# A change to a kernel

A Trainium2 kernel in Tile. Each change is traced through the code before it is run; then its result is given, and at the end why.

## The kernel

This version passes the check below.

~~~python
import math
from contextlib import ExitStack
import concourse.bass as bass
import concourse.tile as tile
from concourse import bass_isa, mybir
from concourse.masks import make_identity
from concourse._compat import with_exitstack
F32 = mybir.dt.float32
AF = mybir.ActivationFunctionType
ALU = mybir.AluOpType
AX = mybir.AxisListType
PSUM = bass.MemoryType.PSUM
DRAM = bass.MemoryType.DRAM
P = 128
TB = 512
NQ = TB // P
EPS_LN = 1e-5
EPS_SM = 1e-15
@with_exitstack
def two_cross_attentions(
    ctx: ExitStack,
    tc: tile.TileContext,
    x: bass.AP,
    xT: bass.AP,
    cT: bass.AP,
    maskT: bass.AP,
    wq0: bass.AP,
    bq0: bass.AP,
    wk0: bass.AP,
    bk0: bass.AP,
    wv0: bass.AP,
    bv0: bass.AP,
    wo0: bass.AP,
    bo0: bass.AP,
    g0: bass.AP,
    b0: bass.AP,
    g0c: bass.AP,
    b0c: bass.AP,
    wq1: bass.AP,
    wk1: bass.AP,
    wv1: bass.AP,
    wo1: bass.AP,
    bo1: bass.AP,
    g1: bass.AP,
    b1: bass.AP,
    out: bass.AP,
):
    nc = tc.nc
    B, S, D = x.shape
    K = maskT.shape[1]
    E = wq0.shape[1]
    H = 16
    DK = E // H
    HD = D // H
    assert K == P and DK == 64 and HD == 32
    ND = D // P
    NE = E // P
    NG = H // 4
    SPB = S // TB
    NB = B * SPB
    scaling = 1.0 / math.sqrt(HD)
    def where(t):
        return t // SPB, (t % SPB) * TB
    ctx.enter_context(tc.manual_schedule(engines={mybir.EngineType.PE}))
    const = ctx.enter_context(tc.tile_pool(name="const", bufs=1))
    dram = ctx.enter_context(tc.tile_pool(name="dram", bufs=1, space=DRAM))
    mpool = ctx.enter_context(tc.tile_pool(name="mpool", bufs=2))
    sp = ctx.enter_context(tc.tile_pool(name="sp", bufs=6))
    p_sc = ctx.enter_context(tc.tile_pool(name="p_sc", bufs=1, space=PSUM))
    p_mm = ctx.enter_context(tc.tile_pool(name="p_mm", bufs=2, space=PSUM))
    p_av = ctx.enter_context(tc.tile_pool(name="p_av", bufs=2, space=PSUM))
    ident = const.tile([P, P], F32, tag="ident", name="ident")
    make_identity(nc, ident)
    eps_sm = const.tile([P, 1], F32, tag="eps", name="eps_sm")
    nc.vector.memset(eps_sm, EPS_SM)
    mhalf = const.tile([P, 1], F32, tag="mhalf", name="mhalf")
    nc.vector.memset(mhalf, -0.5)
    ones = const.tile([P, 32], F32, tag="ones", name="ones")
    nc.vector.memset(ones, 1.0)
    gmax = const.tile([P, NB * NE], F32, tag="gmax", name="gmax")
    nM = const.tile([P, 1], F32, tag="nM", name="nM")
    v0 = const.tile([P, B, E], F32, tag="v0", name="v0")
    k1 = const.tile([P, NG, B * K], F32, tag="k1", name="k1")
    v1 = const.tile([P, B, D], F32, tag="v1", name="v1")
    bq1 = const.tile([P, NG], F32, tag="bq1", name="bq1")
    def weights(pool, w, name, tag=None):
        n, m = w.shape
        sb = pool.tile([P, n // P, m], F32, tag=tag or name, name=name)
        nc.sync.dma_start(sb, w.rearrange("(c p) m -> p c m", p=P))
        return sb
    def columns(pool, v, name):
        sb = pool.tile(list(v.shape), F32, tag=name, name=name)
        nc.sync.dma_start(sb, v)
        return sb
    def row(pool, v, name):
        sb = pool.tile([P, v.shape[1]], F32, tag=name, name=name)
        nc.sync.dma_start(sb, v.partition_broadcast(P).rearrange("p o m -> p (o m)"))
        return sb
    def load_mask(t):
        b, q0 = where(t)
        m = mpool.tile([P, TB], F32, tag="mask", name=f"mask_{t}")
        nc.gpsimd.dma_start(m, maskT[b, :, q0 : q0 + TB])
        return m
    scores = {
        (t, e): dram.tile([P, 2 * TB], F32, tag=f"s_{t}_{e}", name=f"s_{t}_{e}")
        for t in range(NB)
        for e in range(NE)
    }
    fetched = {}
    def fetch(t, e):
        s = sp.tile([P, 2, TB], F32, tag="s", name=f"sl_{t}_{e}")
        nc.sync.dma_start(s.rearrange("p j q -> p (j q)"), scores[t, e])
        fetched[t, e] = s
    with tc.tile_pool(name="w1", bufs=1) as w1, tc.tile_pool(name="a2", bufs=2) as a2, tc.tile_pool(
        name="a4", bufs=4
    ) as a4:
        cTs = weights(w1, cT, "cT")
        wk0s = weights(w1, wk0, "wk0", tag="wkv0")
        bk0s = columns(w1, bk0, "bk0")
        bq0s = columns(w1, bq0, "bq0")
        wq0s = weights(w1, wq0, "wq0")
        def load_x(t):
            b, q0 = where(t)
            xt = a2.tile([P, ND, TB], F32, tag="xt", name=f"xt_{t}")
            nc.sync.dma_start(xt, xT[b, :, q0 : q0 + TB].rearrange("(c p) q -> p c q", p=P))
            return xt
        loaded = {t: (load_x(t), load_mask(t)) for t in range(2)}
        k0 = w1.tile([P, NE, B * K], F32, tag="k0", name="k0")
        for e in range(NE):
            ps = p_mm.tile([P, TB], F32, tag="mm", name=f"psk0_{e}")
            for c in range(ND):
                nc.tensor.matmul(
                    ps[:, : B * K], wk0s[:, c, e * P : (e + 1) * P], cTs[:, c, :],
                    start=(c == 0), stop=(c == ND - 1),
                )
            nc.vector.tensor_scalar_add(k0[:, e, :], ps[:, : B * K], bk0s[:, e : e + 1])
        wv0s = weights(w1, wv0, "wv0", tag="wkv0")
        bv0s = row(w1, bv0, "bv0")
        wk1s = weights(w1, wk1, "wk1")
        wv1s = weights(w1, wv1, "wv1")
        wo0s = weights(const, wo0, "wo0")
        wq1s = weights(const, wq1, "wq1")
        wo1s = weights(const, wo1, "wo1")
        bo0s, g0s, b0s = row(const, bo0, "bo0"), row(const, g0, "g0"), row(const, b0, "b0")
        bo1s, g1s, b1s = row(w1, bo1, "bo1"), row(const, g1, "g1"), row(const, b1, "b1")
        g0cs, b0cs = columns(w1, g0c, "g0c"), columns(w1, b0c, "b0c")
        def queries(t, e):
            xt = loaded[t][0]
            pool, tag = (p_mm, "mm") if e % 2 == 0 else (p_av, "av")
            ps = pool.tile([P, TB], F32, tag=tag, name=f"psq0_{t}_{e}")
            for c in range(ND):
                nc.tensor.matmul(
                    ps, wq0s[:, c, e * P : (e + 1) * P], xt[:, c, :],
                    start=(c == 0), stop=(c == ND - 1),
                )
            q = a4.tile([P, TB], F32, tag="q", name=f"q0_{t}_{e}")
            nc.scalar.activation(q, ps, AF.Identity, bias=bq0s[:, e : e + 1])
            return q
        def masked_scores(t, e0, qs):
            b, _ = where(t)
            mask = loaded[t][1]
            st = p_sc.tile([P, 2, 2, TB], F32, tag="sc", name=f"st_{t}_{e0}")
            for n, q in enumerate(qs):
                for j in range(2):
                    rows = slice(j * DK, (j + 1) * DK)
                    nc.tensor.matmul(
                        st[:, n, j, :], k0[rows, e0 + n, b * K : (b + 1) * K], q[rows, :],
                        start=True, stop=True,
                    )
            for n in range(2):
                sm = a4.tile([P, 2, TB], F32, tag="sm", name=f"sm_{t}_{e0 + n}")
                i = t * NE + e0 + n
                nc.vector.tensor_tensor_reduce(
                    out=sm, in0=st[:, n], in1=mask.unsqueeze(1).to_broadcast([P, 2, TB]),
                    scale=1.0, scalar=-3.4028234e38, op0=ALU.mult, op1=ALU.max,
                    accum_out=gmax[:, i : i + 1],
                )
                nc.sync.dma_start(scores[t, e0 + n], sm.rearrange("p j q -> p (j q)"))
        held = None
        for t in range(NB):
            if t not in loaded:
                loaded[t] = (load_x(t), load_mask(t))
            for e in range(0, NE, 2):
                qs = [queries(t, e), queries(t, e + 1)]
                if held is not None:
                    masked_scores(*held)
                held = (t, e, qs)
        masked_scores(*held)
        top = a2.tile([P, 1], F32, tag="top", name="top")
        nc.vector.tensor_reduce(top, gmax, AX.X, ALU.max)
        whole = a2.tile([P, 1], F32, tag="top", name="whole")
        nc.gpsimd.partition_all_reduce(whole, top, P, bass_isa.ReduceOp.max)
        nc.vector.tensor_scalar_mul(nM, whole, -1.0)
        for b in range(B):
            for n in range(E // TB):
                ps = p_mm.tile([P, TB], F32, tag="mm", name=f"psv0_{b}_{n}")
                for c in range(ND):
                    nc.tensor.matmul(
                        ps, cTs[:, c, b * K : (b + 1) * K], wv0s[:, c, n * TB : (n + 1) * TB],
                        start=(c == 0), stop=(c == ND - 1),
                    )
                nc.vector.tensor_tensor(
                    v0[:, b, n * TB : (n + 1) * TB], ps, bv0s[:, n * TB : (n + 1) * TB], ALU.add
                )
        for b in range(B):
            ps = p_av.tile([P, TB], F32, tag="av", name=f"psv1_{b}")
            for c in range(ND):
                nc.tensor.matmul(
                    ps, cTs[:, c, b * K : (b + 1) * K], wv1s[:, c, :],
                    start=(c == 0), stop=(c == ND - 1),
                )
            nc.scalar.copy(v1[:, b, :], ps)
        for g in range(NG):
            ps = p_mm.tile([P, TB], F32, tag="mm", name=f"psk1_{g}")
            for c in range(ND):
                nc.tensor.matmul(
                    ps[:, : B * K], wk1s[:, c, g * P : (g + 1) * P], cTs[:, c, :],
                    start=(c == 0), stop=(c == ND - 1),
                )
            nc.scalar.copy(k1[:, g, :], ps[:, : B * K])
        ps = p_av.tile([P, TB], F32, tag="av", name="psbq1")
        for g in range(NG):
            for c in range(ND):
                nc.tensor.matmul(
                    ps[:, g : g + 1], wq1s[:, c, g * P : (g + 1) * P], b0cs[:, c : c + 1],
                    start=(c == 0), stop=(c == ND - 1),
                )
        nc.vector.tensor_copy(bq1, ps[:, :NG])
        for c in range(ND):
            nc.vector.tensor_scalar_mul(wq1s[:, c, :], wq1s[:, c, :], g0cs[:, c : c + 1])
        nc.gpsimd.tensor_tensor(b0s, b0s, bo1s, ALU.add)
    two = ctx.enter_context(tc.tile_pool(name="two", bufs=2, reuse_waits="tile"))
    one = ctx.enter_context(tc.tile_pool(name="one", bufs=1, reuse_waits="tile"))
    up = ctx.enter_context(tc.tile_pool(name="up", bufs=6, reuse_waits="tile"))
    eight = ctx.enter_context(tc.tile_pool(name="eight", bufs=8, reuse_waits="tile"))
    small = ctx.enter_context(tc.tile_pool(name="small", bufs=6, reuse_waits="tile"))
    sel = one.tile([P, NG, K], F32, tag="sel", name="sel")
    for g in range(NG):
        for r in range(4):
            rows = slice(32 * r, 32 * (r + 1))
            nc.vector.tensor_scalar(
                sel[rows, g, :], ident[rows, 32 * r + g : 32 * r + g + 1].to_broadcast([32, K]),
                -1.0, None, ALU.mult,
            )
    tops = [one.tile([P, NQ, P], F32, tag=f"tops{n}", name=f"tops{n}") for n in range(2)]
    for n in range(2):
        nc.gpsimd.memset(tops[n], 0.0)
    probs0, uTs, masks = {}, {}, {}
    def front0(t, e):
        if e == 0:
            masks[t] = load_mask(t)
        if (t, e) not in fetched:
            fetch(t, e)
        s = fetched.pop((t, e))
        nc.scalar.activation(s, s, AF.Exp, bias=nM)
        engine = nc.vector if t == 0 and e % 2 else nc.gpsimd
        engine.tensor_tensor(s, s, masks[t].unsqueeze(1).to_broadcast([P, 2, TB]), ALU.mult)
        probs0[t, e] = s
    def attend0(t, g):
        b, _ = where(t)
        p = [probs0[t, 2 * g + j // 2][:, j % 2, :] for j in range(4)]
        ps = p_av.tile([P, TB], F32, tag="av", name=f"den0_{t}_{g}")
        for j in range(4):
            nc.tensor.matmul(ps[32 * j : 32 * (j + 1), :], ones, p[j], start=True, stop=True)
        den = two.tile([P, TB], F32, tag="den", name=f"dens0_{t}_{g}")
        nc.scalar.activation(den, ps, AF.Identity, bias=eps_sm)
        nc.vector.reciprocal(den, den)
        u = up.tile([P, 2, TB], F32, tag="uT", name=f"uT_{t}_{g}")
        for half in range(2):
            ps = p_av.tile([P, TB], F32, tag="av", name=f"u0_{t}_{g}_{half}")
            for j in range(4):
                d = (4 * g + j) * DK + half * 32
                nc.tensor.matmul(
                    ps[32 * j : 32 * (j + 1), :], v0[:, b, d : d + 32], p[j], start=True, stop=True
                )
            nc.scalar.copy(u[:, half, :], ps)
            nc.gpsimd.tensor_tensor(u[:, half, :], u[:, half, :], den, ALU.mult)
        uTs[t, g] = u
    def statistics(z, name):
        bn = small.tile([P, 6], F32, tag="bn", name=f"bn{name}")
        nc.vector.bn_stats(bn, z)
        mv = small.tile([P, 2], F32, tag="mv", name=f"mv{name}")
        nc.vector.bn_aggr(mv, bn)
        rstd = small.tile([P, 1], F32, tag="rstd", name=f"rstd{name}")
        nc.vector.tensor_scalar_add(rstd, mv[:, 1:2], EPS_LN)
        nc.gpsimd.tensor_tensor(rstd, rstd, mhalf, ALU.pow)
        shift = small.tile([P, 1], F32, tag="shift", name=f"shift{name}")
        nc.vector.scalar_tensor_tensor(shift, mv[:, 0:1], -1.0, rstd, ALU.mult, ALU.mult)
        return rstd, shift
    zs, ys, open0 = {}, {}, {}
    def project0(t, i, half):
        b, q0 = where(t)
        if half == 0:
            xb = eight.tile([P, D], F32, tag="z", name=f"z_{t}_{i}")
            nc.sync.dma_start(xb, x[b, q0 + i * P : q0 + (i + 1) * P, :])
            nc.gpsimd.tensor_tensor(xb, xb, bo0s, ALU.add)
            open0[t, i] = xb, p_mm.tile([P, D], F32, tag="mm", name=f"pso0_{t}_{i}")
        xb, ps = open0[t, i]
        for n in range(4 * half, 4 * half + 4):
            nc.tensor.matmul(
                ps, uTs[t, n // 2][:, n % 2, i * P : (i + 1) * P], wo0s[:, n, :],
                start=(n == 0), stop=(n == NE - 1),
            )
        if half == 0:
            return
        nc.vector.tensor_tensor(xb, ps, xb, ALU.add)
        rstd, shift = statistics(xb, f"0_{t}_{i}")
        nc.scalar.activation(xb, xb, AF.Identity, bias=shift, scale=rstd)
        y = eight.tile([P, D], F32, tag="y", name=f"y_{t}_{i}")
        nc.gpsimd.tensor_tensor(y, xb, g0s, ALU.mult)
        nc.gpsimd.tensor_tensor(y, y, b0s, ALU.add)
        zs[t, i], ys[t, i] = xb, y
    yTs, q1s = {}, {}
    def turn(t, i):
        if i == 0:
            yTs[t] = one.tile([P, ND, TB], F32, tag="yT", name=f"yT_{t}")
        z = zs.pop((t, i))
        tr = p_mm.tile([P, ND, P], F32, tag="mm", name=f"tr_{t}_{i}")
        for c in range(ND):
            nc.tensor.transpose(tr[:, c, :], z[:, c * P : (c + 1) * P], ident)
        nc.scalar.copy(yTs[t][:, :, i * P : (i + 1) * P], tr)
    def queries1(t, g):
        if g == 0:
            q1s[t] = one.tile([P, NG, TB], F32, tag="q1", name=f"q1_{t}")
        ps = p_mm.tile([P, TB], F32, tag="mm", name=f"psq1_{t}_{g}")
        for c in range(ND):
            nc.tensor.matmul(
                ps, wq1s[:, c, g * P : (g + 1) * P], yTs[t][:, c, :],
                start=(c == 0), stop=(c == ND - 1),
            )
        nc.scalar.activation(q1s[t][:, g, :], ps, AF.Identity, bias=bq1[:, g : g + 1])
    def maxima(t, g):
        b, _ = where(t)
        ps = p_sc.tile([P, 4, NQ, K], F32, tag="sc", name=f"mx_{t}_{g}")
        for i in range(NQ):
            for r in range(4):
                rows = slice(32 * r, 32 * (r + 1))
                nc.tensor.matmul(
                    ps[:, r, i, :], q1s[t][rows, g, i * P : (i + 1) * P],
                    k1[rows, g, b * K : (b + 1) * K], start=True, stop=True,
                )
        to = tops[t % 2].rearrange("p i (r n) -> p r i n", n=32)[:, :, :, g : g + 1]
        nc.vector.tensor_reduce(to.rearrange("p r i o -> p r (i o)"), ps, AX.X, ALU.max)
    tTs = {}
    def turn_maxima(t):
        tr = p_mm.tile([P, NQ, P], F32, tag="mm", name=f"trm_{t}")
        for i in range(NQ):
            nc.tensor.transpose(tr[:, i, :], tops[t % 2][:, i, :], ident)
        tT = two.tile([P, TB], F32, tag="tT", name=f"tT_{t}")
        nc.vector.tensor_copy(tT, tr.rearrange("p i q -> p (i q)"))
        tTs[t] = tT
    probs1, ctxs = {}, {}
    def scores1(t, g):
        b, _ = where(t)
        ps = p_sc.tile([P, 4, TB], F32, tag="sc", name=f"s1_{t}_{g}")
        for r in range(4):
            rows = slice(32 * r, 32 * (r + 1))
            nc.tensor.matmul(
                ps[:, r, :], k1[rows, g, b * K : (b + 1) * K], q1s[t][rows, g, :],
                start=True, stop=False,
            )
        for r in range(4):
            rows = slice(32 * r, 32 * (r + 1))
            nc.tensor.matmul(ps[:, r, :], sel[rows, g, :], tTs[t][rows, :], start=False, stop=True)
        p1 = two.tile([P, 4, TB], F32, tag="p1", name=f"p1_{t}_{g}")
        nc.scalar.activation(p1, ps, AF.Exp, scale=scaling)
        probs1[t, g] = p1
    def attend1(t, g):
        b, _ = where(t)
        p1 = probs1.pop((t, g))
        if g == 0:
            ctxs[t] = two.tile([P, NG, TB], F32, tag="ctx", name=f"ctx_{t}")
        ps = p_av.tile([P, TB], F32, tag="av", name=f"den1_{t}_{g}")
        for r in range(4):
            nc.tensor.matmul(
                ps[32 * r : 32 * (r + 1), :], ones, p1[:, r, :], start=True, stop=True
            )
        den = two.tile([P, TB], F32, tag="den", name=f"dens1_{t}_{g}")
        nc.scalar.copy(den, ps)
        nc.vector.reciprocal(den, den)
        ps = p_av.tile([P, TB], F32, tag="av", name=f"u1_{t}_{g}")
        for r in range(4):
            h = 4 * g + r
            nc.tensor.matmul(
                ps[32 * r : 32 * (r + 1), :], v1[:, b, h * HD : (h + 1) * HD], p1[:, r, :],
                start=True, stop=True,
            )
        nc.scalar.copy(ctxs[t][:, g, :], ps)
        nc.vector.tensor_tensor(ctxs[t][:, g, :], ctxs[t][:, g, :], den, ALU.mult)
    def project1(t, i):
        b, q0 = where(t)
        y = ys.pop((t, i))
        ps = p_mm.tile([P, D], F32, tag="mm", name=f"pso1_{t}_{i}")
        for g in range(NG):
            nc.tensor.matmul(
                ps, ctxs[t][:, g, i * P : (i + 1) * P], wo1s[:, g, :],
                start=(g == 0), stop=(g == NG - 1),
            )
        nc.vector.tensor_tensor(y, ps, y, ALU.add)
        rstd, shift = statistics(y, f"1_{t}_{i}")
        nc.scalar.activation(y, y, AF.Identity, bias=shift, scale=rstd)
        nc.gpsimd.tensor_tensor(y, y, g1s, ALU.mult)
        nc.gpsimd.tensor_tensor(y, y, b1s, ALU.add)
        nc.sync.dma_start(out[b, q0 + i * P : q0 + (i + 1) * P, :], y)
    def fronts(t, g):
        front0(t, 2 * g)
        front0(t, 2 * g + 1)
    def steps(t):
        X, M, S, V = maxima, turn_maxima, scores1, attend1
        F, A, Pr, T, Q, E = fronts, attend0, project0, turn, queries1, project1
        n, f, l = t + 1, t + 2, t - 1
        return [
            (F, f, 0), (X, t, 0), (E, l, 0), (X, t, 1), (E, l, 1), (F, f, 1), (X, t, 2), (E, l, 2),
            (X, t, 3), (E, l, 3), (A, f, 0), (Pr, n, 0, 0), (M, t), (Pr, n, 0, 1), (S, t, 0),
            (Pr, n, 1, 0), (F, f, 2), (S, t, 1), (V, t, 0), (Pr, n, 1, 1), (S, t, 2), (V, t, 1),
            (Pr, n, 2, 0), (A, f, 1), (S, t, 3), (V, t, 2), (Pr, n, 2, 1), (F, f, 3), (Pr, n, 3, 0),
            (V, t, 3), (Pr, n, 3, 1), (A, f, 2), (T, n, 0), (T, n, 1), (T, n, 2), (A, f, 3), (T, n, 3),
            (Q, n, 0), (Q, n, 1), (Q, n, 2), (Q, n, 3),
        ]
    for t in range(-2, NB + 1):
        for step, of, *rest in steps(t):
            if 0 <= of < NB:
                step(of, *rest)
def kernel(**inputs):
    import numpy as np
    import concourse.bacc as bacc
    from concourse.bass_utils import run_bass_kernel_spmd
    a = {k: np.asarray(v) for k, v in inputs.items()}
    x, cx, mask = a["x"], a["ctx_1024"], a["mask_BxSxS2_ik1"]
    def columns(v):
        return v.reshape(-1, P).T
    wo0 = a["L0_xattn_Wo"]
    laid = {
        "x": x,
        "xT": x.transpose(0, 2, 1),
        "cT": cx.reshape(-1, cx.shape[-1]).T,
        "maskT": mask.transpose(0, 2, 1),
        "wq0": a["L0_xattn_Wq"],
        "bq0": columns(a["L0_xattn_bq"]),
        "wk0": a["L0_xattn_Wk"],
        "bk0": columns(a["L0_xattn_bk"]),
        "wv0": a["L0_xattn_Wv"],
        "bv0": a["L0_xattn_bv"][None],
        "wo0": wo0.reshape(4, 4, 2, 32, -1).transpose(0, 2, 1, 3, 4).reshape(wo0.shape),
        "bo0": a["L0_xattn_bo"][None],
        "g0": a["L0_xattn_gamma"][None],
        "b0": a["L0_xattn_beta"][None],
        "g0c": columns(a["L0_xattn_gamma"]),
        "b0c": columns(a["L0_xattn_beta"]),
        "wq1": a["L1_xattn_Wq"].T,
        "wk1": a["L1_xattn_Wk"].T,
        "wv1": a["L1_xattn_Wv"].T,
        "wo1": a["L1_xattn_Wo"].T,
        "bo1": a["L1_xattn_bo"][None],
        "g1": a["L1_xattn_ln_gamma"][None],
        "b1": a["L1_xattn_ln_beta"][None],
    }
    nc = bacc.Bacc("TRN2", target_bir_lowering=False, num_devices=1)
    arrays, args = {}, []
    for name, v in laid.items():
        v = np.ascontiguousarray(v)
        arrays[f"in_{name}_dram"] = v
        args.append(
            nc.dram_tensor(f"in_{name}_dram", v.shape, mybir.dt.from_np(v.dtype), kind="ExternalInput").ap()
        )
    res = nc.dram_tensor("out_0_dram", x.shape, F32, kind="ExternalOutput").ap()
    with tile.TileContext(nc) as tc:
        two_cross_attentions(tc, *args, res)
    r = run_bass_kernel_spmd(nc, [arrays], core_ids=[0])
    return r.results[0]["out_0_dram"]
~~~

## The check

Each version is built for the chip and then run in the instruction-level simulator with its race detector on. The run must end, and the outputs must be finite and agree with the reference within bounds. A version can fail by a data race, a semaphore race, a deadlock, NaN or inf, wrong values, a read of memory that it has not written, or a refusal by the build. The simulator fills memory that was never written with NaN and refuses most reads of bytes that still belong to an earlier tile. Tile gives a tile its slot at its first write; tiles of one tag take their slots in the order in which the code first writes them, while other ready work may be reordered; a deadlock over slots is found when the kernel is built.

## Change 1, to the kernel above

~~~diff
--- before.py
+++ after.py
@@ -16,6 +16,7 @@
 NQ = TB // P
 EPS_LN = 1e-5
 EPS_SM = 1e-15
+LAG = 2
 @with_exitstack
 def two_cross_attentions(
     ctx: ExitStack,
@@ -61,33 +62,34 @@
     scaling = 1.0 / math.sqrt(HD)
     def where(t):
         return t // SPB, (t % SPB) * TB
-    ctx.enter_context(tc.manual_schedule(engines={mybir.EngineType.PE}))
+    E_ = mybir.EngineType
+    ctx.enter_context(
+        tc.manual_schedule(engines={E_.PE, E_.Activation, E_.DVE, E_.Pool, E_.SP})
+    )
     const = ctx.enter_context(tc.tile_pool(name="const", bufs=1))
+    xs = ctx.enter_context(tc.tile_pool(name="xs", bufs=2))
     dram = ctx.enter_context(tc.tile_pool(name="dram", bufs=1, space=DRAM))
-    mpool = ctx.enter_context(tc.tile_pool(name="mpool", bufs=2))
-    sp = ctx.enter_context(tc.tile_pool(name="sp", bufs=6))
     p_sc = ctx.enter_context(tc.tile_pool(name="p_sc", bufs=1, space=PSUM))
     p_mm = ctx.enter_context(tc.tile_pool(name="p_mm", bufs=2, space=PSUM))
     p_av = ctx.enter_context(tc.tile_pool(name="p_av", bufs=2, space=PSUM))
+    def mm_tile(name):
+        return p_mm.tile([P, TB], F32, tag="mm", name=name)
+    def av_tile(name):
+        return p_av.tile([P, TB], F32, tag="av", name=name)
     ident = const.tile([P, P], F32, tag="ident", name="ident")
     make_identity(nc, ident)
-    eps_sm = const.tile([P, 1], F32, tag="eps", name="eps_sm")
-    nc.vector.memset(eps_sm, EPS_SM)
     mhalf = const.tile([P, 1], F32, tag="mhalf", name="mhalf")
     nc.vector.memset(mhalf, -0.5)
     ones = const.tile([P, 32], F32, tag="ones", name="ones")
     nc.vector.memset(ones, 1.0)
-    gmax = const.tile([P, NB * NE], F32, tag="gmax", name="gmax")
-    nM = const.tile([P, 1], F32, tag="nM", name="nM")
-    v0 = const.tile([P, B, E], F32, tag="v0", name="v0")
+    ncs = const.tile([P, NB * NE], F32, tag="ncs", name="ncs")
     k1 = const.tile([P, NG, B * K], F32, tag="k1", name="k1")
     v1 = const.tile([P, B, D], F32, tag="v1", name="v1")
     bq1 = const.tile([P, NG], F32, tag="bq1", name="bq1")
-    def weights(pool, w, name, tag=None):
-        n, m = w.shape
-        sb = pool.tile([P, n // P, m], F32, tag=tag or name, name=name)
-        nc.sync.dma_start(sb, w.rearrange("(c p) m -> p c m", p=P))
-        return sb
+    wide = const.tile([P, 2 * ND, TB], F32, tag="wide", name="wq0")
+    wq0s = wide.rearrange("p c m -> p (c m)").rearrange("p (c m) -> p c m", c=ND)
+    def chunks(w):
+        return w.rearrange("(c p) m -> p c m", p=P)
     def columns(pool, v, name):
         sb = pool.tile(list(v.shape), F32, tag=name, name=name)
         nc.sync.dma_start(sb, v)
@@ -96,186 +98,242 @@
         sb = pool.tile([P, v.shape[1]], F32, tag=name, name=name)
         nc.sync.dma_start(sb, v.partition_broadcast(P).rearrange("p o m -> p (o m)"))
         return sb
-    def load_mask(t):
-        b, q0 = where(t)
-        m = mpool.tile([P, TB], F32, tag="mask", name=f"mask_{t}")
-        nc.gpsimd.dma_start(m, maskT[b, :, q0 : q0 + TB])
-        return m
-    scores = {
-        (t, e): dram.tile([P, 2 * TB], F32, tag=f"s_{t}_{e}", name=f"s_{t}_{e}")
+    u_dram = {
+        (t, g): dram.tile([P, 2 * TB], F32, tag=f"u_{t}_{g}", name=f"u_{t}_{g}")
         for t in range(NB)
-        for e in range(NE)
+        for g in range(NG)
     }
-    fetched = {}
-    def fetch(t, e):
-        s = sp.tile([P, 2, TB], F32, tag="s", name=f"sl_{t}_{e}")
-        nc.sync.dma_start(s.rearrange("p j q -> p (j q)"), scores[t, e])
-        fetched[t, e] = s
+    halves = [range(0, NB // 2), range(NB // 2, NB)]
+    den_dram = [
+        dram.tile([len(h) * H, TB], F32, tag=f"den_{n}", name=f"den_{n}") for n, h in enumerate(halves)
+    ]
+    r_dram = [
+        dram.tile([len(h) * H, TB], F32, tag=f"r_{n}", name=f"r_{n}") for n, h in enumerate(halves)
+    ]
+    def den_rows(of, t, g):
+        r0 = (t % (NB // 2)) * H + 4 * g
+        return of[t // (NB // 2)][r0 : r0 + 4, :]
     with tc.tile_pool(name="w1", bufs=1) as w1, tc.tile_pool(name="a2", bufs=2) as a2, tc.tile_pool(
         name="a4", bufs=4
-    ) as a4:
-        cTs = weights(w1, cT, "cT")
-        wk0s = weights(w1, wk0, "wk0", tag="wkv0")
+    ) as a4, tc.tile_pool(name="a8", bufs=8) as a8:
+        cTs = w1.tile([P, ND, B * K], F32, tag="cT", name="cT")
+        nc.sync.dma_start(cTs, chunks(cT))
+        first = w1.tile([P, 2 * ND, TB], F32, tag="first", name="wk0")
+        wk0s = first.rearrange("p c m -> p (c m)").rearrange("p (c m) -> p c m", c=ND)
+        W = 2 * P
+        nc.sync.dma_start(wk0s[:, :, :W], chunks(wk0)[:, :, :W])
         bk0s = columns(w1, bk0, "bk0")
         bq0s = columns(w1, bq0, "bq0")
-        wq0s = weights(w1, wq0, "wq0")
         def load_x(t):
             b, q0 = where(t)
-            xt = a2.tile([P, ND, TB], F32, tag="xt", name=f"xt_{t}")
+            xt = xs.tile([P, ND, TB], F32, tag="xt", name=f"xt_{t}")
             nc.sync.dma_start(xt, xT[b, :, q0 : q0 + TB].rearrange("(c p) q -> p c q", p=P))
             return xt
-        loaded = {t: (load_x(t), load_mask(t)) for t in range(2)}
+        def load_mask(t):
+            b, q0 = where(t)
+            m = a4.tile([P, TB], F32, tag="mask", name=f"mask_{t}")
+            nc.gpsimd.dma_start(m, maskT[b, :, q0 : q0 + TB])
+            return m
+        masks = {0: load_mask(0)}
+        xts = {0: load_x(0)}
+        nc.sync.dma_start(wq0s[:, :, :W], chunks(wq0)[:, :, :W])
+        for n in range(1, E // W):
+            at = slice(n * W, (n + 1) * W)
+            nc.sync.dma_start(wk0s[:, :, at], chunks(wk0)[:, :, at])
+            nc.sync.dma_start(wq0s[:, :, at], chunks(wq0)[:, :, at])
+        bv0s = row(w1, bv0, "bv0")
         k0 = w1.tile([P, NE, B * K], F32, tag="k0", name="k0")
-        for e in range(NE):
-            ps = p_mm.tile([P, TB], F32, tag="mm", name=f"psk0_{e}")
+        v0 = w1.tile([P, B, E], F32, tag="v0", name="v0")
+        def keys0(e):
+            ps = mm_tile(f"psk0_{e}")
             for c in range(ND):
                 nc.tensor.matmul(
                     ps[:, : B * K], wk0s[:, c, e * P : (e + 1) * P], cTs[:, c, :],
                     start=(c == 0), stop=(c == ND - 1),
                 )
             nc.vector.tensor_scalar_add(k0[:, e, :], ps[:, : B * K], bk0s[:, e : e + 1])
-        wv0s = weights(w1, wv0, "wv0", tag="wkv0")
-        bv0s = row(w1, bv0, "bv0")
-        wk1s = weights(w1, wk1, "wk1")
-        wv1s = weights(w1, wv1, "wv1")
-        wo0s = weights(const, wo0, "wo0")
-        wq1s = weights(const, wq1, "wq1")
-        wo1s = weights(const, wo1, "wo1")
-        bo0s, g0s, b0s = row(const, bo0, "bo0"), row(const, g0, "g0"), row(const, b0, "b0")
-        bo1s, g1s, b1s = row(w1, bo1, "bo1"), row(const, g1, "g1"), row(const, b1, "b1")
-        g0cs, b0cs = columns(w1, g0c, "g0c"), columns(w1, b0c, "b0c")
-        def queries(t, e):
-            xt = loaded[t][0]
-            pool, tag = (p_mm, "mm") if e % 2 == 0 else (p_av, "av")
-            ps = pool.tile([P, TB], F32, tag=tag, name=f"psq0_{t}_{e}")
+        wv0s = []
+        def load_wv0():
+            w = w1.tile([P, 2 * ND, TB], F32, tag="first", name="wv0")
+            w = w.rearrange("p c m -> p (c m)").rearrange("p (c m) -> p c m", c=ND)
+            nc.sync.dma_start(w, chunks(wv0))
+            wv0s.append(w)
+        def values0(b, n):
+            ps = mm_tile(f"psv0_{b}_{n}")
+            at = slice(n * TB, (n + 1) * TB)
             for c in range(ND):
                 nc.tensor.matmul(
-                    ps, wq0s[:, c, e * P : (e + 1) * P], xt[:, c, :],
+                    ps, cTs[:, c, b * K : (b + 1) * K], wv0s[0][:, c, at],
+                    start=(c == 0), stop=(c == ND - 1),
+                )
+            nc.vector.tensor_tensor(v0[:, b, at], ps, bv0s[:, at], ALU.add)
+        def queries0(t, e):
+            ps = mm_tile(f"psq0_{t}_{e}")
+            for c in range(ND):
+                nc.tensor.matmul(
+                    ps, wq0s[:, c, e * P : (e + 1) * P], xts[t][:, c, :],
                     start=(c == 0), stop=(c == ND - 1),
                 )
             q = a4.tile([P, TB], F32, tag="q", name=f"q0_{t}_{e}")
             nc.scalar.activation(q, ps, AF.Identity, bias=bq0s[:, e : e + 1])
             return q
-        def masked_scores(t, e0, qs):
+        tops0, probs0 = {}, {}
+        def scores0(t, g, qs):
             b, _ = where(t)
-            mask = loaded[t][1]
-            st = p_sc.tile([P, 2, 2, TB], F32, tag="sc", name=f"st_{t}_{e0}")
+            st = p_sc.tile([P, 2, 2, TB], F32, tag="sc", name=f"st_{t}_{g}")
             for n, q in enumerate(qs):
                 for j in range(2):
                     rows = slice(j * DK, (j + 1) * DK)
                     nc.tensor.matmul(
-                        st[:, n, j, :], k0[rows, e0 + n, b * K : (b + 1) * K], q[rows, :],
+                        st[:, n, j, :], k0[rows, 2 * g + n, b * K : (b + 1) * K], q[rows, :],
                         start=True, stop=True,
                     )
+            top = a2.tile([P, 2], F32, tag="top", name=f"top_{t}_{g}")
             for n in range(2):
-                sm = a4.tile([P, 2, TB], F32, tag="sm", name=f"sm_{t}_{e0 + n}")
-                i = t * NE + e0 + n
+                sm = a8.tile([P, 2, TB], F32, tag="sm", name=f"sm_{t}_{2 * g + n}")
                 nc.vector.tensor_tensor_reduce(
-                    out=sm, in0=st[:, n], in1=mask.unsqueeze(1).to_broadcast([P, 2, TB]),
+                    out=sm, in0=st[:, n], in1=masks[t].unsqueeze(1).to_broadcast([P, 2, TB]),
                     scale=1.0, scalar=-3.4028234e38, op0=ALU.mult, op1=ALU.max,
-                    accum_out=gmax[:, i : i + 1],
-                )
-                nc.sync.dma_start(scores[t, e0 + n], sm.rearrange("p j q -> p (j q)"))
-        held = None
-        for t in range(NB):
-            if t not in loaded:
-                loaded[t] = (load_x(t), load_mask(t))
-            for e in range(0, NE, 2):
-                qs = [queries(t, e), queries(t, e + 1)]
-                if held is not None:
-                    masked_scores(*held)
-                held = (t, e, qs)
-        masked_scores(*held)
-        top = a2.tile([P, 1], F32, tag="top", name="top")
-        nc.vector.tensor_reduce(top, gmax, AX.X, ALU.max)
-        whole = a2.tile([P, 1], F32, tag="top", name="whole")
-        nc.gpsimd.partition_all_reduce(whole, top, P, bass_isa.ReduceOp.max)
-        nc.vector.tensor_scalar_mul(nM, whole, -1.0)
-        for b in range(B):
-            for n in range(E // TB):
-                ps = p_mm.tile([P, TB], F32, tag="mm", name=f"psv0_{b}_{n}")
-                for c in range(ND):
+                    accum_out=top[:, n : n + 1],
+                )
+                probs0[t, 2 * g + n] = sm
+            tops0[t, g] = top
+        def exponentials0(t, g, both=False):
+            top = tops0.pop((t, g))
+            whole = a2.tile([P, 2], F32, tag="whole", name=f"whole_{t}_{g}")
+            nc.gpsimd.partition_all_reduce(whole, top, P, bass_isa.ReduceOp.max)
+            i = t * NE + 2 * g
+            nc.vector.tensor_scalar_mul(ncs[:, i : i + 2], whole, -1.0)
+            for n in range(2):
+                s = probs0[t, 2 * g + n]
+                nc.scalar.activation(s, s, AF.Exp, bias=ncs[:, i + n : i + n + 1])
+                engine = nc.vector if both and n else nc.gpsimd
+                engine.tensor_tensor(
+                    s, s, masks[t].unsqueeze(1).to_broadcast([P, 2, TB]), ALU.mult
+                )
+        def attend0(t, g):
+            b, _ = where(t)
+            p = [probs0[t, 2 * g + j // 2][:, j % 2, :] for j in range(4)]
+            ps = av_tile(f"den0_{t}_{g}")
+            for j in range(4):
+                nc.tensor.matmul(ps[32 * j : 32 * (j + 1), :], ones, p[j], start=True, stop=True)
+            den = a2.tile([P, TB], F32, tag="den", name=f"dens0_{t}_{g}")
+            nc.scalar.copy(den, ps)
+            u = a4.tile([P, 2, TB], F32, tag="u", name=f"u0_{t}_{g}")
+            for half in range(2):
+                ps = av_tile(f"psu0_{t}_{g}_{half}")
+                for j in range(4):
+                    d = (4 * g + j) * DK + half * 32
                     nc.tensor.matmul(
-                        ps, cTs[:, c, b * K : (b + 1) * K], wv0s[:, c, n * TB : (n + 1) * TB],
-                        start=(c == 0), stop=(c == ND - 1),
+                        ps[32 * j : 32 * (j + 1), :], v0[:, b, d : d + 32], p[j],
+                        start=True, stop=True,
                     )
-                nc.vector.tensor_tensor(
-                    v0[:, b, n * TB : (n + 1) * TB], ps, bv0s[:, n * TB : (n + 1) * TB], ALU.add
-                )
-        for b in range(B):
-            ps = p_av.tile([P, TB], F32, tag="av", name=f"psv1_{b}")
+                nc.scalar.copy(u[:, half, :], ps)
+            nc.sync.dma_start(
+                den_rows(den_dram, t, g), den.rearrange("(j n) q -> j n q", n=32)[:, 0, :]
+            )
+            nc.sync.dma_start(u_dram[t, g], u.rearrange("p j q -> p (j q)"))
+        bo0s, g0s, b0s = row(const, bo0, "bo0"), row(const, g0, "g0"), row(const, b0, "b0")
+        bo1s, g1s, b1s = row(w1, bo1, "bo1"), row(const, g1, "g1"), row(const, b1, "b1")
+        b0cs = columns(const, b0c, "b0c")
+        g0cs = columns(const, g0c, "g0c")
+        order = [(t, g) for t in range(NB) for g in range(NG)]
+        for j, (t, g) in enumerate(order):
+            if g == 0 and t + 1 < NB:
+                xts[t + 1] = load_x(t + 1)
+                masks[t + 1] = load_mask(t + 1)
+            if t == 0:
+                keys0(2 * g)
+                keys0(2 * g + 1)
+            if j == 4:
+                nc.gpsimd.tensor_tensor(b0s, b0s, bo1s, ALU.add)
+                load_wv0()
+            if 4 < j < 9:
+                values0((j - 5) // 2, (j - 5) % 2)
+            if j == 12:
+                w = w1.tile([P, 2 * ND, TB], F32, tag="first", name="wkv1")
+                wk1s, wv1s = w[:, :ND, :], w[:, ND:, :]
+                nc.sync.dma_start(wk1s, chunks(wk1))
+                nc.sync.dma_start(wv1s, chunks(wv1))
+            qs = [queries0(t, 2 * g)]
+            if j >= 1:
+                exponentials0(*order[j - 1])
+            qs.append(queries0(t, 2 * g + 1))
+            if j >= LAG:
+                attend0(*order[j - LAG])
+            scores0(t, g, qs)
+        wq1s, wo1s = wide[:, :ND, :], wide[:, ND:, :]
+        nc.sync.dma_start(wq1s, chunks(wq1))
+        wo0s = []
+        for n in range(2):
+            w = xs.tile([P, ND, TB], F32, tag="xt", name=f"wo0_{n}")
+            nc.sync.dma_start(w, chunks(wo0)[:, n * ND : (n + 1) * ND, :])
+            wo0s.append(w)
+        nc.sync.dma_start(wo1s, chunks(wo1))
+        def values1(b):
+            ps = mm_tile(f"psv1_{b}")
             for c in range(ND):
                 nc.tensor.matmul(
                     ps, cTs[:, c, b * K : (b + 1) * K], wv1s[:, c, :],
                     start=(c == 0), stop=(c == ND - 1),
                 )
             nc.scalar.copy(v1[:, b, :], ps)
-        for g in range(NG):
-            ps = p_mm.tile([P, TB], F32, tag="mm", name=f"psk1_{g}")
+        def keys1(g):
+            ps = mm_tile(f"psk1_{g}")
             for c in range(ND):
                 nc.tensor.matmul(
                     ps[:, : B * K], wk1s[:, c, g * P : (g + 1) * P], cTs[:, c, :],
                     start=(c == 0), stop=(c == ND - 1),
                 )
             nc.scalar.copy(k1[:, g, :], ps[:, : B * K])
-        ps = p_av.tile([P, TB], F32, tag="av", name="psbq1")
+        two_ncs = w1.tile([P, NB * NE, 2], F32, tag="two_ncs", name="two_ncs")
+        nM = w1.tile([P, 1], F32, tag="nM", name="nM")
+        rel = w1.tile([P, 1], F32, tag="rel", name="rel")
+        dens = w1.tile([P, TB], F32, tag="dens", name="dens")
+        def reciprocals0(n):
+            rows = slice(n * P // 2, (n + 1) * P // 2)
+            nc.sync.dma_start(dens[rows, :], den_dram[n])
+            nc.vector.tensor_scalar(dens[rows, :], dens[rows, :], rel[rows, :], None, ALU.add)
+            nc.vector.reciprocal(dens[rows, :], dens[rows, :])
+            nc.sync.dma_start(r_dram[n], dens[rows, :])
+        values1(0)
+        exponentials0(*order[-1], both=True)
+        nc.vector.tensor_copy(two_ncs, ncs.unsqueeze(2).to_broadcast([P, NB * NE, 2]))
+        nc.vector.tensor_reduce(nM, ncs, AX.X, ALU.min)
         for g in range(NG):
-            for c in range(ND):
-                nc.tensor.matmul(
-                    ps[:, g : g + 1], wq1s[:, c, g * P : (g + 1) * P], b0cs[:, c : c + 1],
-                    start=(c == 0), stop=(c == ND - 1),
-                )
-        nc.vector.tensor_copy(bq1, ps[:, :NG])
-        for c in range(ND):
-            nc.vector.tensor_scalar_mul(wq1s[:, c, :], wq1s[:, c, :], g0cs[:, c : c + 1])
-        nc.gpsimd.tensor_tensor(b0s, b0s, bo1s, ALU.add)
-    two = ctx.enter_context(tc.tile_pool(name="two", bufs=2, reuse_waits="tile"))
-    one = ctx.enter_context(tc.tile_pool(name="one", bufs=1, reuse_waits="tile"))
-    up = ctx.enter_context(tc.tile_pool(name="up", bufs=6, reuse_waits="tile"))
-    eight = ctx.enter_context(tc.tile_pool(name="eight", bufs=8, reuse_waits="tile"))
-    small = ctx.enter_context(tc.tile_pool(name="small", bufs=6, reuse_waits="tile"))
-    sel = one.tile([P, NG, K], F32, tag="sel", name="sel")
-    for g in range(NG):
-        for r in range(4):
-            rows = slice(32 * r, 32 * (r + 1))
-            nc.vector.tensor_scalar(
-                sel[rows, g, :], ident[rows, 32 * r + g : 32 * r + g + 1].to_broadcast([32, K]),
-                -1.0, None, ALU.mult,
-            )
-    tops = [one.tile([P, NQ, P], F32, tag=f"tops{n}", name=f"tops{n}") for n in range(2)]
-    for n in range(2):
-        nc.gpsimd.memset(tops[n], 0.0)
-    probs0, uTs, masks = {}, {}, {}
-    def front0(t, e):
-        if e == 0:
-            masks[t] = load_mask(t)
-        if (t, e) not in fetched:
-            fetch(t, e)
-        s = fetched.pop((t, e))
-        nc.scalar.activation(s, s, AF.Exp, bias=nM)
-        engine = nc.vector if t == 0 and e % 2 else nc.gpsimd
-        engine.tensor_tensor(s, s, masks[t].unsqueeze(1).to_broadcast([P, 2, TB]), ALU.mult)
-        probs0[t, e] = s
-    def attend0(t, g):
-        b, _ = where(t)
-        p = [probs0[t, 2 * g + j // 2][:, j % 2, :] for j in range(4)]
-        ps = p_av.tile([P, TB], F32, tag="av", name=f"den0_{t}_{g}")
-        for j in range(4):
-            nc.tensor.matmul(ps[32 * j : 32 * (j + 1), :], ones, p[j], start=True, stop=True)
-        den = two.tile([P, TB], F32, tag="den", name=f"dens0_{t}_{g}")
-        nc.scalar.activation(den, ps, AF.Identity, bias=eps_sm)
-        nc.vector.reciprocal(den, den)
+            keys1(g)
+        attend0(*order[-2])
+        trc = av_tile("trc")
+        nc.tensor.transpose(trc[:, :P], two_ncs.rearrange("p i j -> p (i j)"), ident)
+        nc.vector.tensor_scalar(rel, trc[:, 0:1], nM, 80.0, ALU.subtract, ALU.min)
+        nc.scalar.activation(rel, rel, AF.Exp)
+        nc.vector.tensor_scalar_mul(rel, rel, EPS_SM)
+        reciprocals0(0)
+        values1(1)
+        attend0(*order[-1])
+        reciprocals0(1)
+    two = ctx.enter_context(tc.tile_pool(name="two", bufs=2))
+    one = ctx.enter_context(tc.tile_pool(name="one", bufs=1))
+    up = ctx.enter_context(tc.tile_pool(name="up", bufs=8))
+    eight = ctx.enter_context(tc.tile_pool(name="eight", bufs=8))
+    late = ctx.enter_context(tc.tile_pool(name="late", bufs=12))
+    small = ctx.enter_context(tc.tile_pool(name="small", bufs=8))
+    uTs, zs, ys, open0 = {}, {}, {}, {}
+    def fetch(t, g):
         u = up.tile([P, 2, TB], F32, tag="uT", name=f"uT_{t}_{g}")
-        for half in range(2):
-            ps = p_av.tile([P, TB], F32, tag="av", name=f"u0_{t}_{g}_{half}")
-            for j in range(4):
-                d = (4 * g + j) * DK + half * 32
-                nc.tensor.matmul(
-                    ps[32 * j : 32 * (j + 1), :], v0[:, b, d : d + 32], p[j], start=True, stop=True
-                )
-            nc.scalar.copy(u[:, half, :], ps)
-            nc.gpsimd.tensor_tensor(u[:, half, :], u[:, half, :], den, ALU.mult)
-        uTs[t, g] = u
+        nc.sync.dma_start(u.rearrange("p j q -> p (j q)"), u_dram[t, g])
+        r = small.tile([P, TB], F32, tag="r", name=f"r_{t}_{g}")
+        nc.sync.dma_start(r, den_rows(r_dram, t, g).unsqueeze(1).to_broadcast([4, 32, TB]))
+        uTs[t, g] = u, r
+    def normalise(t, g):
+        u, r = uTs[t, g]
+        nc.gpsimd.tensor_tensor(u, u, r.unsqueeze(1).to_broadcast([P, 2, TB]), ALU.mult)
+    def residual(t, i):
+        b, q0 = where(t)
+        z = eight.tile([P, D], F32, tag="z", name=f"z_{t}_{i}")
+        nc.sync.dma_start(z, x[b, q0 + i * P : q0 + (i + 1) * P, :])
+        nc.gpsimd.tensor_tensor(z, z, bo0s, ALU.add)
+        zs[t, i] = z
     def statistics(z, name):
         bn = small.tile([P, 6], F32, tag="bn", name=f"bn{name}")
         nc.vector.bn_stats(bn, z)
@@ -283,46 +341,56 @@
         nc.vector.bn_aggr(mv, bn)
         rstd = small.tile([P, 1], F32, tag="rstd", name=f"rstd{name}")
         nc.vector.tensor_scalar_add(rstd, mv[:, 1:2], EPS_LN)
+        shift = small.tile([P, 1], F32, tag="shift", name=f"shift{name}")
+        nc.vector.tensor_scalar_mul(shift, mv[:, 0:1], -1.0)
         nc.gpsimd.tensor_tensor(rstd, rstd, mhalf, ALU.pow)
-        shift = small.tile([P, 1], F32, tag="shift", name=f"shift{name}")
-        nc.vector.scalar_tensor_tensor(shift, mv[:, 0:1], -1.0, rstd, ALU.mult, ALU.mult)
+        nc.gpsimd.tensor_tensor(shift, shift, rstd, ALU.mult)
         return rstd, shift
-    zs, ys, open0 = {}, {}, {}
     def project0(t, i, half):
-        b, q0 = where(t)
         if half == 0:
-            xb = eight.tile([P, D], F32, tag="z", name=f"z_{t}_{i}")
-            nc.sync.dma_start(xb, x[b, q0 + i * P : q0 + (i + 1) * P, :])
-            nc.gpsimd.tensor_tensor(xb, xb, bo0s, ALU.add)
-            open0[t, i] = xb, p_mm.tile([P, D], F32, tag="mm", name=f"pso0_{t}_{i}")
-        xb, ps = open0[t, i]
+            open0[t, i] = mm_tile(f"pso0_{t}_{i}")
+        ps = open0[t, i]
         for n in range(4 * half, 4 * half + 4):
             nc.tensor.matmul(
-                ps, uTs[t, n // 2][:, n % 2, i * P : (i + 1) * P], wo0s[:, n, :],
+                ps, uTs[t, n // 2][0][:, n % 2, i * P : (i + 1) * P], wo0s[half][:, n % 4, :],
                 start=(n == 0), stop=(n == NE - 1),
             )
         if half == 0:
             return
-        nc.vector.tensor_tensor(xb, ps, xb, ALU.add)
-        rstd, shift = statistics(xb, f"0_{t}_{i}")
-        nc.scalar.activation(xb, xb, AF.Identity, bias=shift, scale=rstd)
-        y = eight.tile([P, D], F32, tag="y", name=f"y_{t}_{i}")
-        nc.gpsimd.tensor_tensor(y, xb, g0s, ALU.mult)
+        z = zs[t, i]
+        nc.vector.tensor_tensor(z, ps, z, ALU.add)
+        zs[t, i] = z, statistics(z, f"0_{t}_{i}")
+    def norm0(t, i):
+        z, (rstd, shift) = zs[t, i]
+        nc.scalar.activation(z, z, AF.Identity, bias=shift, scale=rstd)
+        y = late.tile([P, D], F32, tag="y", name=f"y_{t}_{i}")
+        nc.gpsimd.tensor_tensor(y, z, g0s, ALU.mult)
         nc.gpsimd.tensor_tensor(y, y, b0s, ALU.add)
-        zs[t, i], ys[t, i] = xb, y
+        zs[t, i], ys[t, i] = z, y
     yTs, q1s = {}, {}
     def turn(t, i):
         if i == 0:
             yTs[t] = one.tile([P, ND, TB], F32, tag="yT", name=f"yT_{t}")
         z = zs.pop((t, i))
-        tr = p_mm.tile([P, ND, P], F32, tag="mm", name=f"tr_{t}_{i}")
+        tr = (mm_tile if i % 2 else av_tile)(f"tr_{t}_{i}").rearrange("p (c q) -> p c q", c=ND)
         for c in range(ND):
             nc.tensor.transpose(tr[:, c, :], z[:, c * P : (c + 1) * P], ident)
         nc.scalar.copy(yTs[t][:, :, i * P : (i + 1) * P], tr)
+    def fold():
+        ps = av_tile("psbq1")
+        for g in range(NG):
+            for c in range(ND):
+                nc.tensor.matmul(
+                    ps[:, g : g + 1], wq1s[:, c, g * P : (g + 1) * P], b0cs[:, c : c + 1],
+                    start=(c == 0), stop=(c == ND - 1),
+                )
+        nc.vector.tensor_copy(bq1, ps[:, :NG])
+        for c in range(ND):
+            nc.vector.tensor_scalar_mul(wq1s[:, c, :], wq1s[:, c, :], g0cs[:, c : c + 1])
     def queries1(t, g):
         if g == 0:
             q1s[t] = one.tile([P, NG, TB], F32, tag="q1", name=f"q1_{t}")
-        ps = p_mm.tile([P, TB], F32, tag="mm", name=f"psq1_{t}_{g}")
+        ps = mm_tile(f"psq1_{t}_{g}")
         for c in range(ND):
             nc.tensor.matmul(
                 ps, wq1s[:, c, g * P : (g + 1) * P], yTs[t][:, c, :],
@@ -343,13 +411,13 @@
         nc.vector.tensor_reduce(to.rearrange("p r i o -> p r (i o)"), ps, AX.X, ALU.max)
     tTs = {}
     def turn_maxima(t):
-        tr = p_mm.tile([P, NQ, P], F32, tag="mm", name=f"trm_{t}")
+        tr = mm_tile(f"trm_{t}")
         for i in range(NQ):
-            nc.tensor.transpose(tr[:, i, :], tops[t % 2][:, i, :], ident)
+            nc.tensor.transpose(tr[:, i * P : (i + 1) * P], tops[t % 2][:, i, :], ident)
         tT = two.tile([P, TB], F32, tag="tT", name=f"tT_{t}")
-        nc.vector.tensor_copy(tT, tr.rearrange("p i q -> p (i q)"))
+        nc.vector.tensor_copy(tT, tr)
         tTs[t] = tT
-    probs1, ctxs = {}, {}
+    probs1, ctxs, dens1 = {}, {}, {}
     def scores1(t, g):
         b, _ = where(t)
         ps = p_sc.tile([P, 4, TB], F32, tag="sc", name=f"s1_{t}_{g}")
@@ -370,15 +438,14 @@
         p1 = probs1.pop((t, g))
         if g == 0:
             ctxs[t] = two.tile([P, NG, TB], F32, tag="ctx", name=f"ctx_{t}")
-        ps = p_av.tile([P, TB], F32, tag="av", name=f"den1_{t}_{g}")
+        ps = av_tile(f"den1_{t}_{g}")
         for r in range(4):
             nc.tensor.matmul(
                 ps[32 * r : 32 * (r + 1), :], ones, p1[:, r, :], start=True, stop=True
             )
         den = two.tile([P, TB], F32, tag="den", name=f"dens1_{t}_{g}")
         nc.scalar.copy(den, ps)
-        nc.vector.reciprocal(den, den)
-        ps = p_av.tile([P, TB], F32, tag="av", name=f"u1_{t}_{g}")
+        ps = av_tile(f"u1_{t}_{g}")
         for r in range(4):
             h = 4 * g + r
             nc.tensor.matmul(
@@ -386,41 +453,69 @@
                 start=True, stop=True,
             )
         nc.scalar.copy(ctxs[t][:, g, :], ps)
+        nc.vector.reciprocal(den, den)
         nc.vector.tensor_tensor(ctxs[t][:, g, :], ctxs[t][:, g, :], den, ALU.mult)
     def project1(t, i):
-        b, q0 = where(t)
-        y = ys.pop((t, i))
-        ps = p_mm.tile([P, D], F32, tag="mm", name=f"pso1_{t}_{i}")
+        y = ys[t, i]
+        ps = mm_tile(f"pso1_{t}_{i}")
         for g in range(NG):
             nc.tensor.matmul(
                 ps, ctxs[t][:, g, i * P : (i + 1) * P], wo1s[:, g, :],
                 start=(g == 0), stop=(g == NG - 1),
             )
         nc.vector.tensor_tensor(y, ps, y, ALU.add)
-        rstd, shift = statistics(y, f"1_{t}_{i}")
+        ys[t, i] = y, statistics(y, f"1_{t}_{i}")
+    def norm1(t, i):
+        b, q0 = where(t)
+        y, (rstd, shift) = ys.pop((t, i))
         nc.scalar.activation(y, y, AF.Identity, bias=shift, scale=rstd)
         nc.gpsimd.tensor_tensor(y, y, g1s, ALU.mult)
         nc.gpsimd.tensor_tensor(y, y, b1s, ALU.add)
         nc.sync.dma_start(out[b, q0 + i * P : q0 + (i + 1) * P, :], y)
-    def fronts(t, g):
-        front0(t, 2 * g)
-        front0(t, 2 * g + 1)
+    X, M, S, V, E1, O = maxima, turn_maxima, scores1, attend1, project1, norm1
+    L, N, R, Pr, Z, T, Q = fetch, normalise, residual, project0, norm0, turn, queries1
     def steps(t):
-        X, M, S, V = maxima, turn_maxima, scores1, attend1
-        F, A, Pr, T, Q, E = fronts, attend0, project0, turn, queries1, project1
         n, f, l = t + 1, t + 2, t - 1
+        if n < NB:
+            return [
+                (X, t, 0), (Pr, n, 0, 0), (L, f, 0), (X, t, 1), (Pr, n, 0, 1), (X, t, 2), (L, f, 1),
+                (Pr, n, 1, 0), (Z, n, 0), (X, t, 3), (Pr, n, 1, 1), (Pr, n, 2, 0), (Z, n, 1),
+                (N, f, 0), (M, t), (Pr, n, 2, 1), (L, f, 2), (S, t, 0), (Pr, n, 3, 0), (Z, n, 2),
+                (N, f, 1), (S, t, 1), (V, t, 0), (Pr, n, 3, 1), (L, f, 3), (S, t, 2), (V, t, 1),
+                (Z, n, 3), (E1, l, 0), (N, f, 2), (S, t, 3), (V, t, 2), (E1, l, 1), (O, l, 0),
+                (N, f, 3), (V, t, 3), (E1, l, 2), (O, l, 1), (R, f, 0), (E1, l, 3), (R, f, 1),
+                (T, n, 0), (T, n, 1), (O, l, 2), (T, n, 2), (T, n, 3), (R, f, 2), (O, l, 3),
+                (Q, n, 0), (R, f, 3), (Q, n, 1), (Q, n, 2), (Q, n, 3),
+            ]
         return [
-            (F, f, 0), (X, t, 0), (E, l, 0), (X, t, 1), (E, l, 1), (F, f, 1), (X, t, 2), (E, l, 2),
-            (X, t, 3), (E, l, 3), (A, f, 0), (Pr, n, 0, 0), (M, t), (Pr, n, 0, 1), (S, t, 0),
-            (Pr, n, 1, 0), (F, f, 2), (S, t, 1), (V, t, 0), (Pr, n, 1, 1), (S, t, 2), (V, t, 1),
-            (Pr, n, 2, 0), (A, f, 1), (S, t, 3), (V, t, 2), (Pr, n, 2, 1), (F, f, 3), (Pr, n, 3, 0),
-            (V, t, 3), (Pr, n, 3, 1), (A, f, 2), (T, n, 0), (T, n, 1), (T, n, 2), (A, f, 3), (T, n, 3),
-            (Q, n, 0), (Q, n, 1), (Q, n, 2), (Q, n, 3),
+            (X, t, 0), (E1, l, 0), (X, t, 1), (E1, l, 1), (O, l, 0), (X, t, 2), (E1, l, 2), (O, l, 1),
+            (X, t, 3), (E1, l, 3), (O, l, 2), (M, t), (O, l, 3), (S, t, 0), (S, t, 1), (V, t, 0),
+            (S, t, 2), (V, t, 1), (S, t, 3), (V, t, 2), (V, t, 3),
         ]
-    for t in range(-2, NB + 1):
-        for step, of, *rest in steps(t):
+    def go(steps):
+        for step, of, *rest in steps:
             if 0 <= of < NB:
                 step(of, *rest)
+    for g in range(NG):
+        L(0, g)
+        R(0, g)
+        N(0, g)
+    sel = one.tile([P, NG, K], F32, tag="sel", name="sel")
+    for g in range(NG):
+        for r in range(4):
+            rows = slice(32 * r, 32 * (r + 1))
+            nc.vector.tensor_scalar(
+                sel[rows, g, :], ident[rows, 32 * r + g : 32 * r + g + 1].to_broadcast([32, K]),
+                -1.0, None, ALU.mult,
+            )
+    tops = [one.tile([P, NQ, P], F32, tag=f"tops{n}", name=f"tops{n}") for n in range(2)]
+    for n in range(2):
+        nc.vector.memset(tops[n], 0.0)
+    fold()
+    for t in range(-1, NB):
+        go(steps(t))
+    last = NB - 1
+    go([(E1, last, 0), (E1, last, 1), (O, last, 0), (E1, last, 2), (O, last, 1), (E1, last, 3), (O, last, 2), (O, last, 3)])
 def kernel(**inputs):
     import numpy as np
     import concourse.bacc as bacc
~~~

### Trace

1. The diff, in order.
- `LAG = 2` is added, and manual order now covers PE, Activation, DVE, Pool and SP.
- Pools `mpool` and `sp` go and `xs` (2 bufs) arrives. `mm_tile` and `av_tile` wrap the PSUM tags.
- `eps_sm`, `gmax` and `nM` leave `const`; `ncs` and `wide` join it, and `v0` moves to `w1`.
- DRAM now holds `u_dram`, `den_dram` and `r_dram` in place of scores.
- Tag `first` (1 buf) carries wk0, then wv0, then wkv1. Tag `sm` has 8 bufs.
- One loop over `order` holds keys, values, queries, scores, exponentials and attention.
- A tail computes `rel` and the reciprocals. Phase two fetches u and r, with new `steps`.

2. Shapes. `tensor.transpose(trc[:, :P], two_ncs...)` gives NB·NE·2 rows, and `rel` uses all 128 partitions. E = 16·64 = 1024 gives NE = 8, so NB = 8. `values0((j - 5) // 2, (j - 5) % 2)` over four trips fits B = 2 and E/TB = 2. `order` has 32 entries, and ND = NG = 4.

3. PSUM. `sc` is [P, 4, 512] fp32, four banks; `mm` and `av` have two banks each. The total is eight, which is the space present.

4. SBUF in phase two, per partition.
- `const`: 512+32+128+256+4096+4096+32+16384+10240+64 = 35840.
- `xs`: 16384.
- `two`: 40960; `one`: 22528; `up`: 32768; `eight`: 16384; `late`: 24576.
- `small`: 16384 for r plus 1024.
- The sum is 206848 bytes. The Trainium skill's SBUF page gives about 208 KiB usable, so about 6,000 bytes remain. Phase one is about 165 KiB and smaller.

5. Slots of `xt`. `load_x(t + 1)` at g = 0 of block t takes the slot of x_{t-1}, last read by `queries0(t-1, 7)` in an earlier trip. At j = 4, x_2 waits for trip 3's matmuls, which need no DMA issued later on SP. No cycle arises.

6. Slots of `first`. wk0 is last read by `keys0(7)` at j = 3. `load_wv0()` at j = 4 therefore waits only on older PE work. wv0 is read by `values0` at j = 5, 6, 7, 8, and wkv1 replaces it at j = 12. The order of these three tiles is consistent.

7. Slots of `sm`. Group j takes two of eight slots, so `scores0` at j = 4 reuses those of group 0. With LAG = 2, group 0 is read by `attend0` at j = 2, so the slots are free in time. This small lag fits the eight slots.

8. The moved tile `v0`: who writes it before its first read? The only writer is `nc.vector.tensor_tensor(v0[:, b, at], ps, bv0s[:, at], ALU.add)` in `values0`, called under `if 4 < j < 9`. Thus v0[:, 0, 0:512] is written at j = 5, v0[:, 0, 512:1024] at j = 6, and batch 1 at j = 7 and 8. Nothing clears the tile first.

9. The reader is `v0[:, b, d : d + 32]` as the moving or stationary side of the psu0 matmuls in `attend0`, called under `if j >= LAG: attend0(*order[j - LAG])`. First trips:
- j = 0 and 1: no attention.
- j = 2: `attend0(0, 0)` reads columns 0 to 255 of batch 0.
- j = 3: `attend0(0, 1)` reads columns 256 to 511.
- j = 4: `attend0(0, 2)` reads columns 512 to 767.
- j = 5: `values0(0, 0)` writes columns 0 to 511; `attend0(0, 3)` then reads columns 768 to 1023.
- j = 6: `values0(0, 1)` writes columns 512 to 1023.

Four groups read before any writer of their columns, and the first three before any write to the tile at all.

10. Could scheduling move the value matmuls earlier? PE is under `manual_schedule`, so its instructions keep the written order. Even apart from that, a read traced before a write makes the later write wait for the read, not the reverse. wv0 itself cannot land until wk0's last reader at j = 3 is done. The removed version computed all `psv0` tiles before any `attend0`; that ordering is gone and nothing stands in for it.

11. Middle trip j = 16: `attend0(3, 2)` reads batch 0, complete since j = 6. Batch 1 is first read at j = 18, after j = 8. So only the first four groups are affected. At the end, j = 31 attends order[29], and `order[-2]` and `order[-1]` follow by hand, so no group is missed.

12. Other places. `rel` turns −c into M − c, capped at 80, exponentiated and scaled by EPS_SM; row t·16 + 2e + j matches `den_rows`. `wide` is rewritten through the same tile after the last `queries0`, so its old reads come first. `partition_all_reduce` works on SBUF tiles, as Pool requires, since the PSUM page of the Trainium skill keeps GpSimd out of PSUM. In phase two, `L(0, g)` reads `r_dram[0]`, written by `reciprocals0(0)`. At t = −1, `fetch(1, g)` precedes `normalise(1, g)`. None of these fails earlier than trip 2.

13. Weighing. The read of `v0` at j = 2 is certain on every schedule, because its sole writer is traced at j = 5. The bytes are unwritten there, so NaN would follow into `u0`; whether the builder or the simulator objects, the cause met first is the read of memory never written. A deadlock report is a lesser possibility, as the tile's slot is given only at its first write. The forecast is a failure by an uninitialised read.

Verdict before the run: it reads memory that it has not written, or goes out of bounds (chance of passing: 3 in 100).

### Result

The version read memory that it had not written, or went out of bounds.

~~~text
RuntimeError: Attempt to read data for sbuf tensor v0_158 (id: 22) accessed memory that's uninitialized
~~~

## Trying a fix

Steps 8 to 10 found it: `v0_158` in the message is the tile `v0`, read by `attend0(0, 0)` at j = 2, three trips before its first writer. A repair must put `values0` ahead of those reads, which requires wv0 in a slot that does not wait for wk0.

~~~diff
--- before.py
+++ after.py
@@ -155,5 +155,5 @@
         wv0s = []
         def load_wv0():
-            w = w1.tile([P, 2 * ND, TB], F32, tag="first", name="wv0")
+            w = w1.tile([P, 2 * ND, TB], F32, tag="wv0", name="wv0")
             w = w.rearrange("p c m -> p (c m)").rearrange("p (c m) -> p c m", c=ND)
             nc.sync.dma_start(w, chunks(wv0))
@@ -246,9 +246,10 @@
                 keys0(2 * g)
                 keys0(2 * g + 1)
+            if j == 0:
+                load_wv0()
             if j == 4:
                 nc.gpsimd.tensor_tensor(b0s, b0s, bo1s, ALU.add)
-                load_wv0()
-            if 4 < j < 9:
-                values0((j - 5) // 2, (j - 5) % 2)
+            if 0 < j < 5:
+                values0((j - 1) // 2, (j - 1) % 2)
             if j == 12:
                 w = w1.tile([P, 2 * ND, TB], F32, tag="first", name="wkv1")
~~~

Batch 0's halves are now written at j = 1 and 2, before `attend0` reads them at j = 2 and 4; batch 1 is complete at j = 4 and first read at j = 18. The separate slot adds 16384 bytes to phase one's 167680, giving 184064 of about 212,800. LAG, the eight `sm` slots and the tail stay as they are. The remaining risk is a second fault in the untested tail or phase two. Chance of passing: 82 in 100.

The patched version passed the check.

The run confirms the cure: outputs agreed within bounds, tail and phase two included; the patched version was not run on a chip. It gives up the sharing of tag `first` by wv0, for 16384 more bytes. "which requires wv0 in a slot that does not wait for wk0" is too strong: `LAG = 5`, with ten `sm` slots and a longer tail, would also put the writes first by the code.

## Why change 1 failed

The deciding rule is in the check's own text: a version fails by a read of memory that it has not written.

The original kernel wrote every `psv0` result to `v0` before the second phase, where `attend0` ran; no trip condition stood between them.

A chip would meet the same fault (not run): the PE order in the code feeds leftover SBUF bytes into the outputs of the first block.

The trace in hindsight. Steps 8 and 9 decided it, and they hold: they listed the single writer of `v0` with its trips, then set the reads at j = 2 to 5 against them. Step 10 shut the escape through reordering.

The phase-two sum of 206848 bytes recounts, as do the columns per group, the 18 for batch 1's first read and order[29] at j = 31.

Step 2's B = 2 is inferred from the four calls of `values0`, because the input shapes are not printed; the patched version, with the same four calls, agrees with it.

The first result settles that the build accepted the kernel and that no deadlock came first, but leaves the `rel` arithmetic and phase two untested. The patched version keeps that code unaltered and passed, which bears out step 12 as far as the check reaches.

To carry over. When a pipelining change moves a producer and its consumer into one loop under separate trip conditions, tabulate for each column range the trip of its write and of its first read, lag included, and check that the producer's input has a slot by then.
